# A change to a kernel

A Trainium2 kernel in Tile for eight cores. Each change is traced through the code before it is run; then its result is given, and at the end why.

## The reference

~~~python
import numpy as np
import jax
import jax.numpy as jnp
def _softmax(x, axis=-1):
    return jax.nn.softmax(x, axis=axis)
def _gelu(x):
    return jax.nn.gelu(x, approximate=True)
def _silu(x):
    return jax.nn.silu(x)
def _sigmoid(x):
    return jax.nn.sigmoid(x)
def _layernorm(x, axis=-1, eps=1e-05):
    m = jnp.mean(x, axis=axis, keepdims=True)
    v = jnp.var(x, axis=axis, keepdims=True)
    return (x - m) / jnp.sqrt(v + eps)
def _scatter_add(tgt, idx, src, axis=0):
    return tgt.at[idx].add(src)
def _segment_sum(src, seg, n):
    return jax.ops.segment_sum(src, seg, n)
kernel_name = 'mk_prb_d1_jaxref_r8_9037d1'
def setup_float32(seed: int=0):
    np.random.seed(seed)
    _w = jnp.asarray
    def _L0_attn_setup():
        import jax, jax.numpy as jnp
        import numpy as np
        EMBED_DIM = 128
        NUM_HEADS = 16
        HEAD_DIM = EMBED_DIM // NUM_HEADS
        BATCH = 2
        SEQ = 256
        NEG_INF = float('-inf')
        key = jax.random.key(0)
        k1, k2, k3, k4, k5 = jax.random.split(key, 5)
        return {'query': jax.random.normal(k1, (BATCH, SEQ, EMBED_DIM), dtype=jnp.float32), 'key': jax.random.normal(k2, (BATCH, SEQ, EMBED_DIM), dtype=jnp.float32), 'value': jax.random.normal(k3, (BATCH, SEQ, EMBED_DIM), dtype=jnp.float32), 'in_proj_weight': jax.random.normal(k4, (3 * EMBED_DIM, EMBED_DIM), dtype=jnp.float32) * (1.0 / np.sqrt(EMBED_DIM)), 'out_proj_weight': jax.random.normal(k5, (EMBED_DIM, EMBED_DIM), dtype=jnp.float32) * (1.0 / np.sqrt(EMBED_DIM))}
    _L0_attn_in = _L0_attn_setup()
    def _L0_ffn_setup():
        import jax, jax.numpy as jnp
        import numpy as np
        H, I, E_ROUTED, TOP_K = (128, 352, 7, 2)
        B, S = (4, 256)
        def _expert(h, g, u, d):
            return jnp.einsum('...i,hi->...h', jax.nn.silu(h @ g.T) * (h @ u.T), d)
        key = jax.random.key(0)
        ks = jax.random.split(key, 10)
        sc = 0.02
        return {'x': jax.random.normal(ks[0], (B, S, H), dtype=jnp.float32), 'sg': jax.random.normal(ks[1], (I, H), dtype=jnp.float32) * sc, 'su': jax.random.normal(ks[2], (I, H), dtype=jnp.float32) * sc, 'sd': jax.random.normal(ks[3], (H, I), dtype=jnp.float32) * sc, 'rg': jax.random.normal(ks[4], (E_ROUTED, I, H), dtype=jnp.float32) * sc, 'ru': jax.random.normal(ks[5], (E_ROUTED, I, H), dtype=jnp.float32) * sc, 'rd': jax.random.normal(ks[6], (E_ROUTED, H, I), dtype=jnp.float32) * sc, 'wr': jax.random.normal(ks[7], (E_ROUTED, H), dtype=jnp.float32) * sc, 'rb': jnp.zeros((E_ROUTED,), dtype=jnp.float32)}
    _L0_ffn_in = _L0_ffn_setup()
    _d = {'L0_attn_query': _L0_attn_in['query'], 'L0_attn_key': _L0_attn_in['key'], 'L0_attn_value': _L0_attn_in['value'], 'L0_attn_in_proj_weight': _L0_attn_in['in_proj_weight'], 'L0_attn_out_proj_weight': _L0_attn_in['out_proj_weight'], 'L0_ffn_sg': _L0_ffn_in['sg'], 'L0_ffn_su': _L0_ffn_in['su'], 'L0_ffn_sd': _L0_ffn_in['sd'], 'L0_ffn_rg': _L0_ffn_in['rg'], 'L0_ffn_ru': _L0_ffn_in['ru'], 'L0_ffn_rd': _L0_ffn_in['rd'], 'L0_ffn_wr': _L0_ffn_in['wr'], 'L0_ffn_rb': _L0_ffn_in['rb']}
    _x0 = _d['L0_attn_query']
    _d['L0_attn_query'] = jax.random.normal(jax.random.fold_in(jax.random.key(0), 1), (16, 256, 128), dtype=_x0.dtype)
    del _x0
    return _d
def reference_float32(L0_attn_query, L0_attn_key, L0_attn_value, L0_attn_in_proj_weight, L0_attn_out_proj_weight, L0_ffn_sg, L0_ffn_su, L0_ffn_sd, L0_ffn_rg, L0_ffn_ru, L0_ffn_rd, L0_ffn_wr, L0_ffn_rb):
    def _L0_attn_ref(query, key, value, in_proj_weight, out_proj_weight):
        import jax, jax.numpy as jnp
        import numpy as np
        EMBED_DIM = 128
        NUM_HEADS = 16
        HEAD_DIM = EMBED_DIM // NUM_HEADS
        BATCH = 2
        SEQ = 256
        NEG_INF = float('-inf')
        B, T, E = query.shape
        H, D = (NUM_HEADS, HEAD_DIM)
        projected = jnp.einsum('bte,fe->btf', query, in_proj_weight)
        packed = projected.reshape(B, T, 3, H, D).transpose(0, 3, 2, 1, 4)
        q, k, v = (packed[:, :, 0], packed[:, :, 1], packed[:, :, 2])
        q = q / jnp.sqrt(jnp.asarray(D, dtype=q.dtype))
        attention = jnp.einsum('bhtd,bhkd->bhtk', q, k)
        qpos = jnp.arange(T)[:, None]
        kpos = jnp.arange(T)[None, :]
        mask = jnp.where(qpos - kpos >= 0, 0.0, NEG_INF).astype(attention.dtype)
        attention = attention + mask[None, None]
        activation = jax.nn.softmax(attention, axis=-1)
        x = jnp.einsum('bhtk,bhkd->bhtd', activation, v)
        x = x.transpose(0, 2, 1, 3).reshape(B, T, E)
        out = jnp.einsum('bte,fe->btf', x, out_proj_weight)
        return out
    def _L0_ffn_ref(x, sg, su, sd, rg, ru, rd, wr, rb):
        import jax, jax.numpy as jnp
        import numpy as np
        H, I, E_ROUTED, TOP_K = (128, 352, 7, 2)
        B, S = (4, 256)
        def _expert(h, g, u, d):
            return jnp.einsum('...i,hi->...h', jax.nn.silu(h @ g.T) * (h @ u.T), d)
        shared_out = _expert(x, sg, su, sd)
        logits = x @ wr.T + rb
        probs = jax.nn.softmax(logits, axis=-1)
        scores, idx = jax.lax.top_k(probs, TOP_K)
        scores = scores / scores.sum(axis=-1, keepdims=True)
        w = jnp.sum(scores[..., None] * jax.nn.one_hot(idx, E_ROUTED, dtype=x.dtype), axis=-2)
        out = shared_out
        for e in range(E_ROUTED):
            out = out + w[..., e:e + 1] * _expert(x, rg[e], ru[e], rd[e])
        return out
    x = L0_attn_query
    xn = _layernorm(x, axis=-1)
    x = x + _L0_attn_ref(xn, L0_attn_key, L0_attn_value, L0_attn_in_proj_weight, L0_attn_out_proj_weight) + _L0_ffn_ref(xn, L0_ffn_sg, L0_ffn_su, L0_ffn_sd, L0_ffn_rg, L0_ffn_ru, L0_ffn_rd, L0_ffn_wr, L0_ffn_rb)
    return x
_drawn_inputs = setup_float32
def setup_float32(seed=0):
    import zlib
    import numpy as np
    out = dict(_drawn_inputs(seed))
    spreads = {'L0_ffn_rb': (0.0, 0.8)}
    factors = {'L0_ffn_sg': 5.812,
     'L0_ffn_su': 5.644,
     'L0_ffn_sd': 5.678,
     'L0_ffn_rg': 8.0,
     'L0_ffn_ru': 8.0,
     'L0_ffn_rd': 8.0,
     'L0_ffn_wr': 8.0}
    for name, (base, spread) in spreads.items():
        noise = np.random.default_rng([zlib.crc32(name.encode()), seed]).standard_normal(out[name].shape)
        drawn = base * np.exp(spread * noise) if base else spread * noise
        out[name] = jnp.asarray(drawn.astype(out[name].dtype))
    for name, factor in factors.items():
        out[name] = (out[name] * factor).astype(out[name].dtype)
    return out
def setup_inputs():
    return {k: jnp.asarray(v).astype(jnp.bfloat16) for k, v in setup_float32(0).items()}
def reference(**inputs):
    out = reference_float32(**{k: v.astype(jnp.float32) for k, v in inputs.items()})
    return jax.tree.map(lambda v: v.astype(jnp.bfloat16), out)
~~~

## The kernel

This version passes the check below.

~~~python
from contextlib import ExitStack
import concourse.bass as bass
import concourse.tile as tile
from concourse import mybir
from concourse.libnrt import PhysicalAddress, logical_to_physical_core_id
from concourse.replica_groups import get_dma_mask_from_physical
F32 = mybir.dt.float32
BF16 = mybir.dt.bfloat16
U32 = mybir.dt.uint32
ACT = mybir.ActivationFunctionType
OP = mybir.AluOpType
AX = mybir.AxisListType
PSUM = bass.MemoryType.PSUM
EPS = 1e-5
NEG = -1e30
H = 128
I = 352
SAFE = 1e17
E = 7
T = 512
NCH = 22
EARLY = [0, 1, 2, 5, 8, 13, 16, 19]
def input_shard_spec():
    return {"L0_attn_query": (("core_a", "core_b", "hbm"), None, None)}
def segments(c):
    out, lo = [], c * 128
    while lo < (c + 1) * 128:
        e = lo // I
        hi = min((c + 1) * 128, (e + 1) * I)
        p, n = lo - c * 128, hi - lo
        while n:
            s = 128 if (p == 0 and n == 128) else 64 if (p % 64 == 0 and n >= 64) else 32
            out.append((p, s, e))
            p += s
            n -= s
        lo = hi
    return out
def kernel(tc: tile.TileContext, ins: dict, outs: list) -> None:
    nc = tc.nc
    query = ins["L0_attn_query"]
    out = outs[0]
    ctx = ExitStack()
    with ctx:
        const = ctx.enter_context(tc.tile_pool(name="const", bufs=1))
        sb = ctx.enter_context(tc.tile_pool(name="sb", bufs=2))
        dram = ctx.enter_context(tc.tile_pool(name="dram", bufs=1, space=bass.MemoryType.DRAM))
        ps = ctx.enter_context(tc.tile_pool(name="ps", bufs=1, space=PSUM))
        def wide_psum(shape, dtype, name):
            return ps.tile(shape, dtype, name=name, tag="s", bufs=2)
        def small_psum(shape, dtype, name):
            return ps.tile(shape, dtype, name=name, tag="w", bufs=3)
        hand = ctx.enter_context(ExitStack())
        hand.enter_context(tc.manual_schedule())
        x_sb = const.tile([128, 4, H], BF16, name="x_sb")
        xq = query[:, :, :].rearrange("b (p t) h -> b p t h", t=2)
        nc.sync.dma_start(x_sb[:, 0:2, :], xq[0])
        nc.scalar.dma_start(x_sb[:, 2:4, :], xq[1])
        nc.scalar.preload_act_table_set("natural_log_exp_and_others")
        ident = const.tile([128, 128], BF16, name="ident")
        nc.gpsimd.memset(ident[:], 0.0)
        nc.gpsimd.affine_select(ident[:], ident[:], [[-1, 128]], OP.not_equal, 1.0, base=0, channel_multiplier=1)
        wr_sb = const.tile([E, H], BF16, name="wr_sb")
        nc.gpsimd.dma_start(wr_sb[:], ins["L0_ffn_wr"][:, :])
        rb_bc = const.tile([128, E], BF16, name="rb_bc")
        nc.gpsimd.dma_start(rb_bc[:], ins["L0_ffn_rb"][:].unsqueeze(0).to_broadcast([128, E]))
        d_sb = const.tile([128, 8, I], BF16, name="d_sb")
        aT = const.tile([128, 4, 128], BF16, name="aT")
        gT = const.tile([128, 1, 8 * I], BF16, name="gT")
        uT = const.tile([128, 1, 8 * I], BF16, name="uT")
        dT = const.tile([128, NCH, H], BF16, name="dT")
        w_sb = const.tile([128, 4, H], BF16, name="w_sb")
        nc.sync.dma_start(w_sb[:, 0:3, :], ins["L0_attn_in_proj_weight"][:, :].rearrange("(a p) h -> p a h", p=128))
        nc.scalar.dma_start(w_sb[:, 3, :], ins["L0_attn_out_proj_weight"][:, :])
        nc.sync.dma_start(d_sb[:, 1:8, :], ins["L0_ffn_rd"][:, :, :].rearrange("e h i -> h e i"))
        nc.scalar.dma_start(d_sb[:, 0, :], ins["L0_ffn_sd"][:, :])
        nc.sync.dma_start_transpose(uT[:, :, 0:I], ins["L0_ffn_su"][:, :])
        nc.sync.dma_start_transpose(uT[:, :, I : 8 * I], ins["L0_ffn_ru"][:, :, :].rearrange("e i h -> (e i) h"))
        nc.sync.dma_start_transpose(gT[:, :, 0:I], ins["L0_ffn_sg"][:, :])
        nc.sync.dma_start_transpose(gT[:, :, I : 8 * I], ins["L0_ffn_rg"][:, :, :].rearrange("e i h -> (e i) h"))
        nc.sync.dma_start_transpose(dT[:], d_sb[:].rearrange("p e i -> p (e i)"))
        eps = const.tile([128, 1], F32, name="eps")
        nc.vector.memset(eps[:], EPS)
        ones = const.tile([128, 128], BF16, name="ones")
        nc.vector.memset(ones[:], 1.0)
        lg = const.tile([128, 4, 8], F32, name="lg")
        nc.vector.memset(lg[:], -3e38)
        warm = const.tile([128, T], BF16, name="warm")
        nc.vector.memset(warm[:], 0.0)
        od_t = {0: ps.tile([128, T], F32, name="od", tag="od")}
        def spin(n):
            for _ in range(n):
                nc.tensor.matmul(od_t[0][:], warm[:, 0:128], warm[:], start=True, stop=True)
        spin(4)
        vx = const.tile([128, 16, 4, 40], BF16, name="vx")
        nc.vector.memset(vx[:], 0.0)
        vx_f = vx[:].rearrange("p a b c -> p a (b c)")
        hm = const.tile([128, 4], F32, name="hm")
        nc.vector.tensor_reduce(hm[:], ident[:].rearrange("p (g j d) -> p j g d", g=4, j=4), AX.XY, OP.add)
        onesx = const.tile([128, 4, 40], BF16, name="onesx")
        nc.gpsimd.memset(onesx[:], 0.0)
        nc.gpsimd.memset(onesx[:, :, 0:8], 1.0)
        onesx_f = onesx[:].rearrange("p a b -> p (a b)")
        sel = const.tile([8, 8, 128], BF16, name="sel")
        nc.gpsimd.memset(sel[:], 0.0)
        nc.gpsimd.affine_select(sel[:], sel[:], [[-1, 8], [0, 128]], OP.not_equal, 1.0, base=0, channel_multiplier=1)
        iota = const.tile([128, 8], F32, name="iota")
        nc.gpsimd.iota(iota[:], [[1, 8]], base=0, channel_multiplier=0, allow_small_or_imprecise_dtypes=True)
        st = const.tile([128, 4, 6], F32, name="st")
        mv = const.tile([128, 4, 2], F32, name="mv")
        rstd = const.tile([128, 4], F32, name="rstd")
        xn = const.tile([128, 4, H], BF16, name="xn")
        xT = const.tile([128, 4, 128], BF16, name="xT")
        xa = const.tile([128, 2, 256], BF16, name="xa")
        kT = const.tile([128, 2, 256], BF16, name="kT")
        qT = const.tile([128, 2, 256], BF16, name="qT")
        km = const.tile([128, 4, 2, 256], BF16, name="km")
        wrT = const.tile([128, E], BF16, name="wrT")
        xa_f = xa[:].rearrange("h b n -> h (b n)")
        for b in range(2):
            tt = slice(2 * b, 2 * b + 2)
            for t in (2 * b, 2 * b + 1):
                nc.vector.bn_stats(st[:, t, :], x_sb[:, t, :])
            for t in (2 * b, 2 * b + 1):
                nc.vector.bn_aggr(mv[:, t, :], st[:, t, :])
            nc.scalar.activation(rstd[:, tt], mv[:, tt, 1], ACT.Ln, bias=eps[:])
            nc.scalar.activation(rstd[:, tt], rstd[:, tt], ACT.Exp, scale=-0.5)
        px = [None, None]
        for b in range(2):
            px[b] = wide_psum([128, 2, 128], BF16, "px")
            for t in range(2):
                nc.tensor.transpose(px[b][:, t, :], x_sb[:, 2 * b + t, :], ident[:])
            nc.scalar.copy(xT[:, 2 * b : 2 * b + 2, :], px[b][:])
        pa = small_psum([128, 4, 128], BF16, "pa")
        for t in range(4):
            nc.tensor.transpose(pa[:, t, :], w_sb[:, t, :], ident[:])
        nc.scalar.copy(aT[:], pa[:])
        spin(1)
        for t in range(4):
            nc.vector.tensor_scalar(
                xn[:, t, :], x_sb[:, t, :], mv[:, t, 0:1], rstd[:, t : t + 1], OP.subtract, OP.mult
            )
        def transposed(b):
            pt = small_psum([128, 2, 128], BF16, "pt")
            for t in range(2):
                nc.tensor.transpose(pt[:, t, :], xn[:, 2 * b + t, :], ident[:])
            nc.vector.tensor_copy(xa[:, b, :].rearrange("h (p t) -> h t p", t=2), pt[:])
        def project(b):
            pk = small_psum([128, 256], F32, "pk")
            nc.tensor.matmul(pk[:], aT[:, 1, :], xa[:, b, :], start=True, stop=True)
            pq = small_psum([128, 256], F32, "pq")
            nc.tensor.matmul(pq[:], aT[:, 0, :], xa[:, b, :], start=True, stop=True)
            return pk, pq
        def keys(b, pk):
            nc.vector.tensor_copy(kT[:, b, :], pk[:])
        def queries(b, pq):
            if b == 0:
                nc.scalar.mul(qT[:, b, :], pq[:], 8.0**-0.5)
            else:
                nc.vector.tensor_scalar(qT[:, b, :], pq[:], 8.0**-0.5, None, OP.mult)
        def masked(b, j):
            nc.vector.tensor_scalar(km[:, j, b, :], kT[:, b, :], hm[:, j : j + 1], None, OP.mult)
        def values(b):
            pv = small_psum([128, 2, 128], F32, "pv")
            for kb in range(2):
                nc.tensor.matmul(
                    pv[:, kb, :], xa[:, b, 128 * kb : 128 * kb + 128], aT[:, 2, :], start=True, stop=True
                )
            nc.vector.tensor_copy(
                vx[:, 8 * b : 8 * b + 8, :, 0:8], pv[:].rearrange("p t (g j d) -> p (t g) j d", g=4, j=4)
            )
        attnT = const.tile([128, 2, 256], BF16, name="attnT")
        steps = [(b, j, gp) for b in range(2) for j in range(4) for gp in range(2)]
        s_t, p_t = {}, {}
        def scores(i):
            b, j, gp = steps[i]
            s = s_t[i] = wide_psum([128, 2, 512], F32, "s")
            for kb in range(2):
                for gi in range(2):
                    g = 2 * gp + gi
                    r = slice(32 * g, 32 * g + 32)
                    o = slice(0, 256) if kb == 0 else slice(256, 384)
                    nc.tensor.matmul(
                        s[:, gi, o], km[r, j, b, 128 * kb : 128 * kb + 128], qT[r, b, 128 * kb : 256],
                        start=True, stop=True,
                    )
        def soft(i):
            pT = p_t[i] = sb.tile([128, 2, 384], BF16, name="pT", bufs=6)
            nc.scalar.activation(pT[:], s_t.pop(i)[:, :, 0:384], ACT.Exp)
            causal(pT)
        def causal(pT):
            dg = pT[:].rearrange("p g (a c) -> p g a c", a=3)[:, :, 0:3:2, :]
            nc.gpsimd.affine_select(
                dg, dg, [[0, 2], [0, 2], [1, 128]], OP.is_ge, 0.0, base=0, channel_multiplier=-1
            )
        def weighted(b, j):
            pair = [p_t.pop(8 * b + 2 * j + gp) for gp in range(2)]
            w = slice(32 * j, 32 * j + 32)
            blend(
                od_t[b], b, pair, lambda t: vx_f[:, t, w], onesx_f[:, w],
                lambda oi, kb: oi == 0 and kb == 0 and j == 0, j == 3,
            )
        def blend(od, b, pair, v, o, first, last):
            for oi in range(2):
                for kb in range(2):
                    for g in range(4):
                        cols = slice(0, 256) if kb == 0 else slice(256, 384)
                        o0 = oi * 256 + kb * 128
                        nc.tensor.matmul(
                            od[32 * g : 32 * g + 32, o0 : oi * 256 + 256], o if oi else v((2 * b + kb) * 4 + g),
                            pair[g // 2][:, g % 2, cols], start=first(oi, kb), stop=last, skip_group_check=True,
                        )
        def norm(b):
            od = od_t[b]
            rd = rq[:, b, :]
            nc.scalar.activation(rd, od[:, 256:512], ACT.Ln)
            nc.scalar.activation(rd, rd, ACT.Exp, scale=-1.0)
            nc.vector.tensor_tensor(attnT[:, b, :], od[:, 0:256], rd, OP.mult)
        rq = const.tile([128, 2, 256], F32, name="rq")
        def norm_part(k):
            od = od_t[1]
            nc.vector.reciprocal(rq[:, 1, 64 * k : 64 * k + 64], od[:, 256 + 64 * k : 320 + 64 * k])
            if k == 3:
                nc.vector.tensor_tensor(attnT[:, 1, :], od[:, 0:256], rq[:, 1, :], OP.mult)
        fine = const.tile([128, 2], BF16, name="fine")
        junk = const.tile([128, T], BF16, name="junk")
        count = const.tile([1, 1], mybir.dt.int32, name="count")
        rq_f = rq[:].rearrange("p b n -> p (b n)")
        def test(k):
            nc.vector.tensor_scalar(
                junk[:], rq_f, (SAFE, 1.0 / SAFE)[k], None, (OP.is_le, OP.is_ge)[k], OP.min,
                accum_out=fine[:, k : k + 1],
            )
        def tally():
            pc = small_psum([1, 1], F32, "pc")
            for k in range(2):
                nc.tensor.matmul(pc[:], ones[:, 0:1], fine[:, k : k + 1], start=(k == 0), stop=(k == 1))
            nc.vector.tensor_copy(count[:], pc[:])
        def exact():
            keep = sb.tile([128, 128], BF16, name="keep")
            nc.gpsimd.memset(keep[:], 0.0)
            nc.gpsimd.affine_select(keep[:], keep[:], [[-1, 128]], OP.is_ge, NEG, base=0, channel_multiplier=1)
            ods = [ps.tile([128, T], F32, name="od", tag="od"), small_psum([128, T], F32, "ode")]
            for od in ods:
                nc.tensor.matmul(od[:], warm[:, 0:128], warm[:], start=True, stop=True)
            with tc.For_i(0, 4) as j:
                kc = sb.tile([128, 2, 256], BF16, name="kc")
                vc = sb.tile([128, 16, 32], BF16, name="vc")
                oc = sb.tile([128, 32], BF16, name="oc")
                nc.vector.tensor_copy(kc[:], km[:, bass.ds(j, 1), :, :].rearrange("p o b n -> p (o b) n"))
                nc.vector.tensor_copy(vc[:], vx_f[:, :, bass.ds(j * 32, 32)])
                nc.vector.tensor_copy(oc[:], onesx_f[:, bass.ds(j * 32, 32)])
                nm = sb.tile([128, 4, 4], F32, name="nm")
                nmb = sb.tile([128, 4, 4], BF16, name="nmb")
                for t in range(4):
                    b, nk = t // 2, 128 * (t % 2 + 1)
                    for gp in range(2):
                        s = wide_psum([128, 2, 512], F32, "s")
                        for gi in range(2):
                            r = slice(64 * gp + 32 * gi, 64 * gp + 32 * gi + 32)
                            nc.tensor.matmul(
                                s[:, gi, 0:nk], qT[r, b, nk - 128 : nk], kc[r, b, 0:nk],
                                start=True, stop=False, skip_group_check=True,
                            )
                            nc.tensor.matmul(
                                s[:, gi, nk - 128 : nk], ident[:], keep[:],
                                start=False, stop=True, skip_group_check=True,
                            )
                        nc.vector.tensor_reduce(
                            nm[:, t, 2 * gp : 2 * gp + 2], s[:, :, 0:nk], AX.X, OP.max, negate=True
                        )
                nc.vector.tensor_copy(nmb[:], nm[:])
                pn = small_psum([4, 4, 128], BF16, "pn")
                for t in range(4):
                    nc.tensor.transpose(pn[:, t, :], nmb[:, t, :], ident[:])
                nmT = sb.tile([4, 2, 256], BF16, name="nmT")
                nc.vector.tensor_copy(nmT[:].rearrange("g b n -> g (b n)"), pn[:].rearrange("g t p -> g (t p)"))
                for b in range(2):
                    pair = []
                    for gp in range(2):
                        s = wide_psum([128, 2, 512], F32, "s")
                        for gi in range(2):
                            g = 2 * gp + gi
                            r = slice(32 * g, 32 * g + 32)
                            for kb in range(2):
                                o = slice(0, 256) if kb == 0 else slice(256, 384)
                                nc.tensor.matmul(
                                    s[:, gi, o], kc[r, b, 128 * kb : 128 * kb + 128], qT[r, b, 128 * kb : 256],
                                    start=(kb == 0), stop=False, skip_group_check=True,
                                )
                                nc.tensor.matmul(
                                    s[:, gi, o], sel[0:4, g, :], nmT[:, b, 128 * kb : 256],
                                    start=False, stop=(kb == 1), skip_group_check=True,
                                )
                        pT = sb.tile([128, 2, 384], BF16, name="pT", bufs=6)
                        nc.scalar.activation(pT[:], s[:, :, 0:384], ACT.Exp)
                        causal(pT)
                        pair.append(pT)
                    blend(ods[b], b, pair, lambda t: vc[:, t, :], oc[:], lambda oi, kb: False, True)
            for b in range(2):
                nc.vector.reciprocal(rq[:, b, :], ods[b][:, 256:512])
                nc.vector.tensor_tensor(attnT[:, b, :], ods[b][:, 0:256], rq[:, b, :], OP.mult)
        tmp = const.tile([128, 4, E], F32, name="tmp")
        top = const.tile([128, 4, 8], F32, name="top")
        idx = const.tile([128, 4, 8], U32, name="idx")
        idf = const.tile([128, 4, 2], F32, name="idf")
        ex = const.tile([128, 4, 8], F32, name="ex")
        m1 = const.tile([128, 4, 8], F32, name="m1")
        m2 = const.tile([128, 4, 8], F32, name="m2")
        sm = const.tile([128, 4], F32, name="sm")
        wt = const.tile([128, 4, 8], BF16, name="wt")
        wTs = const.tile([8, T], BF16, name="wTs")
        xw = const.tile([128, E, T], BF16, name="xw")
        wb = const.tile([128, 4, T], BF16, name="wb")
        w_dram = dram.tile([4, T], BF16, name="w_dram")
        iob = iota[:].unsqueeze(1).to_broadcast([128, 4, 8])
        ls = const.tile([128, 5, E], F32, name="ls")
        def logits():
            pl = small_psum([128, 5, E], F32, "pl")
            nc.tensor.matmul(pl[:, 4, :], ones[:], wrT[:], start=True, stop=True)
            for t in range(4):
                nc.tensor.matmul(pl[:, t, :], xT[:, t, :], wrT[:], start=True, stop=True)
            nc.vector.tensor_copy(ls[:], pl[:])
        wide = [128, 4, E]
        full = [128, 4, 8]
        tt = nc.vector.tensor_tensor
        def best():
            for t in range(4):
                nc.vector.max(top[:, t, :], lg[:, t, :])
        def place():
            for t in range(4):
                nc.vector.max_index(idx[:, t, :], top[:, t, :], lg[:, t, :])
        def gap():
            tt(ex[:], lg[:], top[:, :, 0:1].to_broadcast(full), OP.subtract)
        def grow():
            nc.scalar.activation(ex[:], ex[:], ACT.Exp)
        def twins():
            tt(m1[:], iob, idf[:, :, 0:1].to_broadcast(full), OP.is_equal)
            tt(m2[:], iob, idf[:, :, 1:2].to_broadcast(full), OP.is_equal)
        route = [
            lambda: None,
            lambda: tt(tmp[:], ls[:, 4:5, :].to_broadcast(wide), mv[:, :, 0:1].to_broadcast(wide), OP.mult),
            lambda: tt(tmp[:], ls[:, 0:4, :], tmp[:], OP.subtract),
            lambda: tt(tmp[:], tmp[:], rstd[:].unsqueeze(2).to_broadcast(wide), OP.mult),
            lambda: tt(lg[:, :, 0:E], tmp[:], rb_bc[:].unsqueeze(1).to_broadcast(wide), OP.add),
            best,
            gap,
            place,
            lambda: nc.vector.tensor_copy(idf[:], idx[:, :, 0:2]),
            twins,
            lambda: tt(m1[:], m1[:], m2[:], OP.add),
            lambda: tt(ex[:], ex[:], m1[:], OP.mult),
            lambda: nc.vector.tensor_reduce(sm[:], ex[:], AX.X, OP.add),
            lambda: nc.vector.reciprocal(sm[:], sm[:]),
            lambda: tt(wt[:], ex[:], sm[:].unsqueeze(2).to_broadcast(full), OP.mult),
        ]
        def spread():
            pwt = small_psum([8, 4, 128], BF16, "pwt")
            for t in range(4):
                nc.tensor.transpose(pwt[:, t, :], wt[:, t, :], ident[:])
            nc.vector.tensor_copy(wTs[:].rearrange("e (b p t) -> e b t p", b=2, t=2), pwt[:].rearrange("e (b t) p -> e b t p", b=2))
            nc.sync.dma_start(w_dram[:], wTs[3:E, :])
            src = w_dram[:].rearrange("(o e) n -> o (e n)", o=1).to_broadcast([128, 4 * T])
            nc.sync.dma_start(wb[:].rearrange("p e n -> p (e n)"), src)
        def scale(e):
            pb = small_psum([128, T], F32, "pb")
            nc.tensor.matmul(pb[:], sel[:, e, :], wTs[:], start=True, stop=True)
            nc.vector.tensor_tensor(xw[:, e, :], xa_f, pb[:], OP.mult)
        def up(dst, c, cols):
            for p, n, e in segments(c):
                rhs = xa_f[:, cols] if e == 0 else xw[:, e - 1, cols]
                nc.tensor.matmul(dst[p : p + n, :], uT[:, 0, c * 128 + p : c * 128 + p + n], rhs, start=True, stop=True)
        u_sb = const.tile([128, len(EARLY), T], BF16, name="u_sb")
        def early_up(k):
            pu = small_psum([128, T], F32, "pu")
            up(pu[:], EARLY[k], slice(0, T))
            nc.vector.tensor_copy(u_sb[:, k, :], pu[:])
        def spread_scale(e):
            nc.vector.tensor_tensor(xw[:, e, :], xa_f, wb[:, e - 3, :], OP.mult)
        def run(*fs):
            for f in fs:
                f()
        transposed(0)
        pw = small_psum([128, 8], BF16, "pw")
        nc.tensor.transpose(pw[:, 0:E], wr_sb[:], ident[0:E, 0:E])
        nc.vector.tensor_copy(wrT[:], pw[:, 0:E])
        spin(1)
        pk, pq = project(0)
        keys(0, pk)
        queries(0, pq)
        logits()
        spin(1)
        run(route[0])
        masked(0, 0)
        run(route[1])
        scores(0)
        scores(1)
        values(0)
        spin(1)
        run(route[2])
        masked(0, 1)
        run(route[3])
        masked(0, 2)
        run(route[4])
        soft(0)
        transposed(1)
        spin(2)
        run(route[5], route[6])
        masked(0, 3)
        run(route[7])
        scores(2)
        soft(1)
        grow()
        pk, pq = project(1)
        run(route[8])
        keys(1, pk)
        run(route[9])
        queries(1, pq)
        run(route[10])
        masked(1, 0)
        run(route[11])
        masked(1, 1)
        run(route[12])
        masked(1, 2)
        run(route[13])
        masked(1, 3)
        run(route[14])
        scores(3)
        soft(2)
        spin(3)
        weighted(0, 0)
        fill = {
            3: [lambda: values(1)],
            4: [lambda: early_up(0), spread],
            5: [lambda: early_up(1)],
            6: [lambda: scale(0)],
            7: [lambda: scale(1)],
            8: [lambda: early_up(2)],
            9: [lambda: scale(2)],
            10: [lambda: early_up(3)],
            11: [lambda: early_up(4)],
            13: [lambda: spread_scale(3), lambda: spread_scale(4), lambda: early_up(5)],
            14: [lambda: spread_scale(5)],
            15: [lambda: spread_scale(6), lambda: early_up(6)],
        }
        for i in range(3, 16):
            if i + 1 < 16:
                scores(i + 1)
            if i == 10:
                norm(0)
                od_t[1] = ps.tile([128, T], F32, name="od", tag="od")
            soft(i)
            run(*fill.get(i, []))
            if i in (4, 6, 8, 14):
                weighted(*steps[i - 2][:2])
            if i in (11, 12):
                weighted(1, i - 11)
        late = nc.gpsimd.nop()
        out_sb = const.tile([128, 4, H], BF16, name="out_sb")
        yT = const.tile([128, T], BF16, name="yT")
        groups = [[0, 1, 3, 4], [2, 5, 6, 7], [8, 9, 10, 11], [13, 12, 14, 15], [16, 17, 18], [19, 20, 21]]
        work = [(b, cs) for b in range(2) for cs in groups]
        y_t, sg_t = {}, {}
        def gate(i):
            b, cs = work[i]
            n = len(cs)
            cols = slice(256 * b, 256 * b + 256)
            pg = wide_psum([128, 4, 256], F32, "pg")
            for k, c in enumerate(cs):
                nc.tensor.matmul(pg[:, k, :], gT[:, 0, c * 128 : (c + 1) * 128], xa[:, b, :], start=True, stop=True)
            sg = sg_t[i] = sb.tile([128, 4, 256], BF16, name="sg")
            nc.scalar.activation(sg[:, 0:n, :], pg[:, 0:n, :], ACT.Silu)
        h_t = {}
        def mix(i):
            b, cs = work[i]
            n = len(cs)
            cols = slice(256 * b, 256 * b + 256)
            sg = sg_t.pop(i)
            hT = h_t[i] = sb.tile([128, 4, 256], BF16, name="hT", bufs=3)
            m = sum(c in EARLY for c in cs)
            k0 = EARLY.index(cs[0])
            nc.gpsimd.tensor_tensor(hT[:, 0:m, :], sg[:, 0:m, :], u_sb[:, k0 : k0 + m, cols], OP.mult)
            for k in range(m, n, 2):
                w = min(2, n - k)
                put = small_psum([128, 2, 256], F32, "put")
                for q in range(w):
                    up(put[:, q, :], cs[k + q], cols)
                nc.vector.tensor_tensor(hT[:, k : k + w, :], sg[:, k : k + w, :], put[:, 0:w, :], OP.mult)
        def down(i):
            b, cs = work[i]
            hT = h_t.pop(i)
            if cs[0] == 0:
                if b == 0:
                    y_t[0] = small_psum([128, 2, 256], F32, "y")
            y = y_t[0][:, b, :]
            for k, c in enumerate(cs):
                nc.tensor.matmul(y, dT[:, c, :], hT[:, k, :], start=(c == 0), stop=(b == 1 and c == groups[-1][-1]))
            if b == 1 and cs[0] == 8:
                project_out(b)
            if b == 1 and cs is groups[-1]:
                finish(b)
        def project_out(b):
            nc.tensor.matmul(y_t[0][:, b, :], aT[:, 3, :], attnT[:, b, :], start=False, stop=(b == 0))
        def finish(b):
            cols = slice(256 * b, 256 * b + 256)
            nc.vector.tensor_copy(yT[:, cols], y_t[0][:, b, :])
            po = small_psum([128, 2, H], BF16, "po")
            for t in range(2):
                nc.tensor.transpose(po[:, t, :], yT[:, 256 * b + t : 256 * b + 256 : 2], ident[:])
            nc.vector.tensor_tensor(out_sb[:, 2 * b : 2 * b + 2, :], po[:], x_sb[:, 2 * b : 2 * b + 2, :], OP.add)
        gate(0)
        early_up(7)
        weighted(1, 3)
        for i in range(len(work)):
            if i + 1 < len(work):
                gate(i + 1)
            mix(i)
            if 0 <= i < 4:
                norm_part(i)
            if i in (4, 5):
                test(i - 4)
            if i > 0:
                down(i - 1)
            if i == 6:
                tally()
                with tc.If(nc.values_load(count[:]) < 256):
                    exact()
                    nc.scalar.preload_act_table_set("silu_and_others")
                project_out(0)
                finish(0)
        down(len(work) - 1)
        hand.close()
        recv = [const.tile([128, 8, 2 * H], BF16, name=f"recv{b}") for b in range(2)]
        o_view = out[:, :, :].rearrange("(r b) (p t) h -> b p r (t h)", b=2, t=2)
        for b in range(2):
            nc.scalar.dma_start(o_view[b][:, 0, :], out_sb[:, 2 * b : 2 * b + 2, :].rearrange("p t h -> p (t h)"))
        tc.hold_ready_signals([list(range(8))], late.ins)
        with tc.collective(replica_groups=[list(range(8))], shared_outs=[r[:] for r in recv], sems=2) as cc:
            for arm in tc.SwitchCoreId([mybir.EngineType.Pool, mybir.EngineType.SP], n=128):
                rank = arm.logical % 8
                base = arm.logical - rank
                phys = [logical_to_physical_core_id(base + r) for r in range(8)]
                masks = [0] + [get_dma_mask_from_physical(phys[r], phys[0]) for r in range(1, 8)]
                for b in range(2):
                    if rank == 0:
                        if b == 0:
                            cc.wait_entry_barrier(synchronizes=[r[:] for r in recv])
                        cc.wait_inc(cc.sems[b], sum(bin(m).count("1") for m in masks), acquire=[recv[b][:]])
                        nc.sync.dma_start(o_view[b][:, 1:8, :], recv[b][:, 1:8, :])
                    else:
                        pa = PhysicalAddress.from_phys(phys[0], node_id=arm.node_id_4)
                        cc.remote_dma(
                            recv[b][:, rank, :], out_sb[:, 2 * b : 2 * b + 2, :].rearrange("p t h -> p (t h)"),
                            remote_sem=cc.sems[b], pid=pa.pnc, routing_id=pa.rid, dma_engine_mask=masks[rank],
                        )
~~~

## The check

Each version is built for the chip and then run in the instruction-level simulator with its race detector on. The run must end, and the outputs must be finite and agree with the reference within bounds. A version can fail by a data race, a semaphore race, a deadlock, NaN or inf, wrong values, a read of memory that it has not written, or a refusal by the build. The simulator fills memory that was never written with NaN and refuses most reads of bytes that still belong to an earlier tile. Tile gives a tile its slot at its first write; tiles of one tag take their slots in the order in which the code first writes them, while other ready work may be reordered; a deadlock over slots is found when the kernel is built.

## Change 1, to the kernel above

~~~diff
--- before.py
+++ after.py
@@ -15,7 +15,10 @@
 NEG = -1e30
 H = 128
 I = 352
-SAFE = 1e17
+CLAMP = 6.375
+SHIFT = -40.0
+TINY = 1e-35
+SAFE = 1e30
 E = 7
 T = 512
 NCH = 22
@@ -96,6 +99,16 @@
         vx_f = vx[:].rearrange("p a b c -> p a (b c)")
         hm = const.tile([128, 4], F32, name="hm")
         nc.vector.tensor_reduce(hm[:], ident[:].rearrange("p (g j d) -> p j g d", g=4, j=4), AX.XY, OP.add)
+        hc = const.tile([128, 2, 4], F32, name="hc")
+        for k in range(2):
+            nc.vector.tensor_scalar(hc[:, k, :], hm[:], (CLAMP, -CLAMP)[k], None, OP.mult)
+        shift = const.tile([128, 1], F32, name="shift")
+        nc.gpsimd.memset(shift[:], SHIFT)
+        tiny = const.tile([128, 1], F32, name="tiny")
+        nc.gpsimd.memset(tiny[:], TINY)
+        limit = const.tile([128, 4], F32, name="limit")
+        nc.gpsimd.memset(limit[:], CLAMP)
+        nc.gpsimd.memset(limit[:, 2:3], SAFE)
         onesx = const.tile([128, 4, 40], BF16, name="onesx")
         nc.gpsimd.memset(onesx[:], 0.0)
         nc.gpsimd.memset(onesx[:, :, 0:8], 1.0)
@@ -151,14 +164,16 @@
             nc.tensor.matmul(pq[:], aT[:, 0, :], xa[:, b, :], start=True, stop=True)
             return pk, pq
         def keys(b, pk):
-            nc.vector.tensor_copy(kT[:, b, :], pk[:])
+            if b == 0:
+                nc.scalar.copy(kT[:, b, :], pk[:])
+            else:
+                nc.vector.tensor_copy(kT[:, b, :], pk[:])
         def queries(b, pq):
-            if b == 0:
-                nc.scalar.mul(qT[:, b, :], pq[:], 8.0**-0.5)
-            else:
-                nc.vector.tensor_scalar(qT[:, b, :], pq[:], 8.0**-0.5, None, OP.mult)
+            nc.vector.tensor_scalar(qT[:, b, :], pq[:], CLAMP, -CLAMP, OP.min, OP.max)
         def masked(b, j):
-            nc.vector.tensor_scalar(km[:, j, b, :], kT[:, b, :], hm[:, j : j + 1], None, OP.mult)
+            nc.vector.tensor_scalar(
+                km[:, j, b, :], kT[:, b, :], hc[:, 0, j : j + 1], hc[:, 1, j : j + 1], OP.min, OP.max
+            )
         def values(b):
             pv = small_psum([128, 2, 128], F32, "pv")
             for kb in range(2):
@@ -185,7 +200,7 @@
                     )
         def soft(i):
             pT = p_t[i] = sb.tile([128, 2, 384], BF16, name="pT", bufs=6)
-            nc.scalar.activation(pT[:], s_t.pop(i)[:, :, 0:384], ACT.Exp)
+            nc.scalar.activation(pT[:], s_t.pop(i)[:, :, 0:384], ACT.Exp, bias=shift[:], scale=8.0**-0.5)
             causal(pT)
         def causal(pT):
             dg = pT[:].rearrange("p g (a c) -> p g a c", a=3)[:, :, 0:3:2, :]
@@ -212,41 +227,55 @@
         def norm(b):
             od = od_t[b]
             rd = rq[:, b, :]
-            nc.scalar.activation(rd, od[:, 256:512], ACT.Ln)
+            nc.scalar.activation(rd, od[:, 256:512], ACT.Ln, bias=tiny[:])
             nc.scalar.activation(rd, rd, ACT.Exp, scale=-1.0)
             nc.vector.tensor_tensor(attnT[:, b, :], od[:, 0:256], rd, OP.mult)
         rq = const.tile([128, 2, 256], F32, name="rq")
         def norm_part(k):
             od = od_t[1]
-            nc.vector.reciprocal(rq[:, 1, 64 * k : 64 * k + 64], od[:, 256 + 64 * k : 320 + 64 * k])
+            if k == 0:
+                nc.vector.tensor_scalar(rq[:, 1, :], od[:, 256:512], TINY, None, OP.max)
+            part = rq[:, 1, 64 * k : 64 * k + 64]
+            nc.vector.reciprocal(part, part)
             if k == 3:
                 nc.vector.tensor_tensor(attnT[:, 1, :], od[:, 0:256], rq[:, 1, :], OP.mult)
-        fine = const.tile([128, 2], BF16, name="fine")
-        junk = const.tile([128, T], BF16, name="junk")
+        peak = const.tile([128, 3], F32, name="peak")
+        bad = const.tile([128, 3], BF16, name="bad")
         count = const.tile([1, 1], mybir.dt.int32, name="count")
-        rq_f = rq[:].rearrange("p b n -> p (b n)")
+        flat = "p b n -> p (b n)"
         def test(k):
-            nc.vector.tensor_scalar(
-                junk[:], rq_f, (SAFE, 1.0 / SAFE)[k], None, (OP.is_le, OP.is_ge)[k], OP.min,
-                accum_out=fine[:, k : k + 1],
-            )
+            src = (qT, kT, rq)[k][:].rearrange(flat)
+            nc.vector.tensor_reduce(peak[:, k : k + 1], src, AX.X, OP.max, apply_absolute_value=True)
         def tally():
+            nc.vector.tensor_tensor(bad[:], peak[:], limit[:, 0:3], OP.is_ge)
             pc = small_psum([1, 1], F32, "pc")
-            for k in range(2):
-                nc.tensor.matmul(pc[:], ones[:, 0:1], fine[:, k : k + 1], start=(k == 0), stop=(k == 1))
+            for k in range(3):
+                nc.tensor.matmul(pc[:], ones[:, 0:1], bad[:, k : k + 1], start=(k == 0), stop=(k == 2))
             nc.vector.tensor_copy(count[:], pc[:])
         def exact():
             keep = sb.tile([128, 128], BF16, name="keep")
             nc.gpsimd.memset(keep[:], 0.0)
             nc.gpsimd.affine_select(keep[:], keep[:], [[-1, 128]], OP.is_ge, NEG, base=0, channel_multiplier=1)
+            keepT = sb.tile([128, 128], BF16, name="keepT")
+            nc.gpsimd.memset(keepT[:], 0.0)
+            nc.gpsimd.affine_select(keepT[:], keepT[:], [[1, 128]], OP.is_ge, NEG, base=0, channel_multiplier=-1)
+            pick = sb.tile([128, 4, 128], BF16, name="pick")
+            nc.vector.tensor_copy(pick[:], ident[:, 0:4].unsqueeze(2).to_broadcast([128, 4, 128]))
             ods = [ps.tile([128, T], F32, name="od", tag="od"), small_psum([128, T], F32, "ode")]
+            qx = sb.tile([128, 2, 256], BF16, name="qx")
+            for b in range(2):
+                pq = wide_psum([128, 256], F32, "pq")
+                nc.tensor.matmul(pq[:], aT[:, 0, :], xa[:, b, :], start=True, stop=True)
+                nc.vector.tensor_scalar(qx[:, b, :], pq[:], 8.0**-0.5, None, OP.mult)
             for od in ods:
                 nc.tensor.matmul(od[:], warm[:, 0:128], warm[:], start=True, stop=True)
             with tc.For_i(0, 4) as j:
                 kc = sb.tile([128, 2, 256], BF16, name="kc")
                 vc = sb.tile([128, 16, 32], BF16, name="vc")
                 oc = sb.tile([128, 32], BF16, name="oc")
-                nc.vector.tensor_copy(kc[:], km[:, bass.ds(j, 1), :, :].rearrange("p o b n -> p (o b) n"))
+                hj = sb.tile([128, 1], F32, name="hj")
+                nc.vector.tensor_copy(hj[:], hm[:, bass.ds(j, 1)])
+                nc.vector.tensor_scalar(kc[:], kT[:], hj[:], None, OP.mult)
                 nc.vector.tensor_copy(vc[:], vx_f[:, :, bass.ds(j * 32, 32)])
                 nc.vector.tensor_copy(oc[:], onesx_f[:, bass.ds(j * 32, 32)])
                 nm = sb.tile([128, 4, 4], F32, name="nm")
@@ -258,7 +287,7 @@
                         for gi in range(2):
                             r = slice(64 * gp + 32 * gi, 64 * gp + 32 * gi + 32)
                             nc.tensor.matmul(
-                                s[:, gi, 0:nk], qT[r, b, nk - 128 : nk], kc[r, b, 0:nk],
+                                s[:, gi, 0:nk], qx[r, b, nk - 128 : nk], kc[r, b, 0:nk],
                                 start=True, stop=False, skip_group_check=True,
                             )
                             nc.tensor.matmul(
@@ -272,8 +301,9 @@
                 pn = small_psum([4, 4, 128], BF16, "pn")
                 for t in range(4):
                     nc.tensor.transpose(pn[:, t, :], nmb[:, t, :], ident[:])
-                nmT = sb.tile([4, 2, 256], BF16, name="nmT")
-                nc.vector.tensor_copy(nmT[:].rearrange("g b n -> g (b n)"), pn[:].rearrange("g t p -> g (t p)"))
+                nmT = sb.tile([128, 2, 256], BF16, name="nmT")
+                nc.vector.memset(nmT[:], 0.0)
+                nc.vector.tensor_copy(nmT[0:4, :, :].rearrange("g b n -> g (b n)"), pn[:].rearrange("g t p -> g (t p)"))
                 for b in range(2):
                     pair = []
                     for gp in range(2):
@@ -284,16 +314,19 @@
                             for kb in range(2):
                                 o = slice(0, 256) if kb == 0 else slice(256, 384)
                                 nc.tensor.matmul(
-                                    s[:, gi, o], kc[r, b, 128 * kb : 128 * kb + 128], qT[r, b, 128 * kb : 256],
+                                    s[:, gi, o], kc[r, b, 128 * kb : 128 * kb + 128], qx[r, b, 128 * kb : 256],
                                     start=(kb == 0), stop=False, skip_group_check=True,
                                 )
                                 nc.tensor.matmul(
-                                    s[:, gi, o], sel[0:4, g, :], nmT[:, b, 128 * kb : 256],
+                                    s[:, gi, o], pick[:, g, :], nmT[:, b, 128 * kb : 256],
+                                    start=False, stop=False, skip_group_check=True,
+                                )
+                                nc.tensor.matmul(
+                                    s[:, gi, 256 * kb : 256 * kb + 128], ident[:], keepT[:],
                                     start=False, stop=(kb == 1), skip_group_check=True,
                                 )
                         pT = sb.tile([128, 2, 384], BF16, name="pT", bufs=6)
                         nc.scalar.activation(pT[:], s[:, :, 0:384], ACT.Exp)
-                        causal(pT)
                         pair.append(pT)
                     blend(ods[b], b, pair, lambda t: vc[:, t, :], oc[:], lambda oi, kb: False, True)
             for b in range(2):
@@ -516,13 +549,13 @@
             mix(i)
             if 0 <= i < 4:
                 norm_part(i)
-            if i in (4, 5):
-                test(i - 4)
+            if i in (1, 2, 4):
+                test(i // 2)
             if i > 0:
                 down(i - 1)
             if i == 6:
                 tally()
-                with tc.If(nc.values_load(count[:]) < 256):
+                with tc.If(nc.values_load(count[:]) > 0):
                     exact()
                     nc.scalar.preload_act_table_set("silu_and_others")
                 project_out(0)
~~~

### Trace

1. Hunks in order.
 - Constants: CLAMP 6.375, SHIFT -40, TINY 1e-35, SAFE 1e30.
 - New const tiles hc [128,2,4], shift, tiny and limit [128,4].
 - `keys(0)` moves to the scalar engine. `queries` clamps and no longer scales. `masked` clamps with two pointer scalars.
 - `soft` gains bias and scale.
 - `norm` gains a Ln bias. `norm_part(0)` copies od with a floor, then reciprocals run in place.
 - fine and junk go; peak and bad come. `test` and `tally` are rewritten.
 - `exact`: new sb tiles keepT, pick, qx and hj; two extra tag "s" tiles; nmT grows to 128 partitions; the mask moves to a matmul and `causal` goes.
 - Loop: `test` runs at i = 1, 2, 4, and the branch becomes `> 0`.

2. Who writes the new small tiles? hc comes from `hm[:]` times ±6.375 on the vector engine, right after the reduce that fills hm. shift, tiny and limit come from gpsimd memsets over all 128 partitions. limit is filled with 6.375, then column 2 with 1e30, so `limit[:, 0:3]` is [6.375, 6.375, 1e30]. The Trainium skill's GPSIMD page warns about a Pool instruction reading partitions that another core wrote. Here the second memset writes the same core's own partitions and reads nothing. All bytes are written before use.

3. Does the masked clamp still zero the other heads? For hm = 0, hc is 0 and -0: min(k, 0) is at most 0, and the max with -0 gives 0. For hm = 1 the result is k clamped to ±6.375. Both pointer scalars are F32, which satisfies the same-dtype rule in the Trainium skill's DVE scalar-operand page. kT, hc and km all start at partition 0. The products are right.

4. Does the move of `keys(0)` to the scalar queue close a slot cycle? Before the change the scalar engine emptied pq of batch 0 and the vector engine emptied pk; now they swap. Tag "w" has 3 slots: pt, pw, pk, then pq takes pt's, pl takes pw's, and the next, pv, takes pk's, which the scalar copy frees. That copy waits only for the projection matmul. On its queue only xT, aT and the statistics activations stand before it, and none needs pv. The vector engine's pq read likewise waits only for its matmul. No cycle.

5. Is the score scaled exactly once? The scores are clamped q times clamped k, and `activation(..., bias=shift[:], scale=8.0**-0.5)` supplies 1/sqrt(8). The scalar engine computes func(scale*in + bias), so the exponent is s/sqrt(8) - 40. Its upper bound is 8·6.375²/2.828 = 115, less 40 = 75, and exp(75) is about 3.7e32. Over 256 keys that is about 1e35, under 3.4e38, and multiplied by values of a few units it is still finite. The upper triangle is finite before affine_select zeroes it.

6. Can a denominator be too small? Layer-normed inputs and weights of spread 1/sqrt(128) give q and k of spread about 1, so scores are a few units. One visible key with score -8 gives exp(-48), about 1e-21. bf16 holds that, and TINY is negligible beside it. The constant factor exp(-40) cancels in od/denominator. rq near 1e17 to 1e21 times od near 1e-17 is an ordinary fp32 number. If every term underflows, Ln(1e-35) gives rq of 1e35, above 1e30 and therefore flagged. The Trainium skill does not give a Ln input range; values here lie far from fp32's ends.

7. norm_part: k = 0 reads `od[:, 256:512]` after `weighted(1, 3)`, floors it and stores all 256 columns of `rq[:, 1, :]`. Then columns 0:64 are inverted in place. k = 1 takes 64:128, k = 2 takes 128:192, and k = 3 takes 192:256 and then multiplies. Each column is inverted once. These are same-engine read-after-write accesses on tiles, which Tile tracks.

8. Are tests run too early? i = 1: 1//2 = 0, qT. i = 2: 1, kT. i = 4: 2, rq, after norm_part(3) at i = 3 and norm(0) at step 10. All three peak columns exist before `tally` at i = 6. qT saturates at 6.375, exactly representable in bf16, so is_ge catches a clamped q. kT is stored unclamped, so any altered k is at least 6.375 in magnitude and is caught.

9. Does the count mean the right thing? bad holds 0 or 1. The three matmuls, start at k = 0 and stop at k = 2, sum the 128 partitions of each column. Zero skips `exact`, matching `> 0`. The largest total, 384, is exact in fp32. The reduce takes bf16 into F32 with max, so no low-precision sum is made. If the data exceeds 6.375 the exact branch is merely entered.

10. The exact branch's slots. The two pq tiles use tag "s": 1 KiB each in a 4 KiB slot, two slots. gate(7)'s pg is released by its Silu, already issued. The loop allocates 8 + 4 tiles per trip, and the two more beforehand are each released by their vector read. In tag "w", y and ode stay live, while pc is released and pn takes the third slot. PSUM stays at 4 + 3 + 1 = 8 banks. SBUF grows by under 6 KiB, far from full.

11. Exact arithmetic. qx is the unclamped scaled query. kc is kT times hj, where hj is copied from hm column j in the same trip. nmT is zeroed on 128 partitions, then rows 0:4 are filled. `pick[p, g, :]` is 1 only for p = g, so the matmul adds row g of nmT. No uninitialised row meets a zero weight.

12. The mask. keepT keeps 0 where query - key >= 0 and otherwise holds -1e30, with keys on partitions. The destinations 0:128 and 256:384 are the diagonal blocks of kb = 0 and 1. For each gi, start is set only at kb = 0; the PSUM page says this clears the whole bank's bits, so the first kb = 1 matmul overwrites 256:384 and later ones add. Exp then gives 0 above the diagonal, so dropping `causal` loses nothing.

13. Row tiles: the K = 32 score matmul is followed by full K = 128 matmuls into the same bank. The full-height operand needs the row group the earlier one used, where the old four-row operand sat in row group 0. No added pair has disjoint row groups. Two gi values lie in different banks.

14. Nothing found survives. The riskiest new access is the in-place rq sequence feeding `test(2)`, closed by norm_part(3) preceding i = 4; the widest numeric risk is exp(75), closed by the bound in step 5. The forecast is a pass, with residual doubt over builder handling of the new operands.

Verdict before the run: it passes the check (chance of passing: 87 in 100).

### Result

The version passed the check.

## Why change 1 passed

A near version produced NaN or inf:

~~~text
concourse.bass_interp.WorkerFailure: Worker process crashed during simulation: 1 (exit code 1), 2 (exit code 1), 3 (exit code 1), 4 (exit code 1), 5 (exit code 1), 6 (exit code 1), 7 (exit code 1), 8 (exit code 1)
Worker 1 raised bass_rust.NonfiniteError: dt.float32@s_247_set:[[1024, 128], [512, 2], [1, 384]]_acted has 7213 nonfinite elements, 7.337443033854167%
(The other workers' errors are in this exception's `raised`, and on stderr.)
~~~

From that version to this one (the hunks that bear on the fault; 7 others are left out):

~~~diff
--- before.py
+++ after.py
@@ -16,5 +16,8 @@
 H = 128
 I = 352
-SAFE = 1e17
+CLAMP = 6.375
+SHIFT = -40.0
+TINY = 1e-35
+SAFE = 1e30
 E = 7
 T = 512
@@ -97,4 +100,14 @@
         hm = const.tile([128, 4], F32, name="hm")
         nc.vector.tensor_reduce(hm[:], ident[:].rearrange("p (g j d) -> p j g d", g=4, j=4), AX.XY, OP.add)
+        hc = const.tile([128, 2, 4], F32, name="hc")
+        for k in range(2):
+            nc.vector.tensor_scalar(hc[:, k, :], hm[:], (CLAMP, -CLAMP)[k], None, OP.mult)
+        shift = const.tile([128, 1], F32, name="shift")
+        nc.gpsimd.memset(shift[:], SHIFT)
+        tiny = const.tile([128, 1], F32, name="tiny")
+        nc.gpsimd.memset(tiny[:], TINY)
+        limit = const.tile([128, 4], F32, name="limit")
+        nc.gpsimd.memset(limit[:], CLAMP)
+        nc.gpsimd.memset(limit[:, 2:3], SAFE)
         onesx = const.tile([128, 4, 40], BF16, name="onesx")
         nc.gpsimd.memset(onesx[:], 0.0)
@@ -152,12 +165,14 @@
             return pk, pq
         def keys(b, pk):
-            nc.vector.tensor_copy(kT[:, b, :], pk[:])
+            if b == 0:
+                nc.scalar.copy(kT[:, b, :], pk[:])
+            else:
+                nc.vector.tensor_copy(kT[:, b, :], pk[:])
         def queries(b, pq):
-            if b == 0:
-                nc.scalar.mul(qT[:, b, :], pq[:], 8.0**-0.5)
-            else:
-                nc.vector.tensor_scalar(qT[:, b, :], pq[:], 8.0**-0.5, None, OP.mult)
+            nc.vector.tensor_scalar(qT[:, b, :], pq[:], CLAMP, -CLAMP, OP.min, OP.max)
         def masked(b, j):
-            nc.vector.tensor_scalar(km[:, j, b, :], kT[:, b, :], hm[:, j : j + 1], None, OP.mult)
+            nc.vector.tensor_scalar(
+                km[:, j, b, :], kT[:, b, :], hc[:, 0, j : j + 1], hc[:, 1, j : j + 1], OP.min, OP.max
+            )
         def values(b):
             pv = small_psum([128, 2, 128], F32, "pv")
@@ -186,5 +201,5 @@
         def soft(i):
             pT = p_t[i] = sb.tile([128, 2, 384], BF16, name="pT", bufs=6)
-            nc.scalar.activation(pT[:], s_t.pop(i)[:, :, 0:384], ACT.Exp, scale=60.0)
+            nc.scalar.activation(pT[:], s_t.pop(i)[:, :, 0:384], ACT.Exp, bias=shift[:], scale=8.0**-0.5)
             causal(pT)
         def causal(pT):
~~~

The place most likely to break is the exponential in `soft`. The near version computes `ACT.Exp, scale=60.0` over unclamped scores. An fp32 exponential overflows above about 88.7, so any score above about 1.48 becomes inf. The message names the activated read of an `s` tile, [128, 2, 384]. Its 7213 nonfinite elements out of 98304 are the stated 7.337%, about the tail expected above 1.48 for scores of spread near 1.

Here `bias=shift[:], scale=8.0**-0.5` replaces that scale. `queries` bounds q by `CLAMP, -CLAMP`, and `masked` bounds k through `hc`, zero outside one head. Eight products give at most 8·6.375² = 325.1; times 0.3536 that is 114.95, less 40 about 75. The exponential is near 3.6e32, and 256 of them near 9e34, below 3.4e38.

The shift cancels in the ratio, and `TINY` keeps the logarithm and reciprocal off zero. Clamped or vanishing rows are caught by `test` and sent to `exact()`. The rule is fp32 range applied to the code, with the Trainium skill's `func(scale * in + bias)`. That the shift alone would suffice on these inputs was not run.

On a chip. No chip run of this version is shown, and a pass in the simulator leaves that open.

The trace in hindsight. Step 5 decided it: scale applied once, exponent at most about 75, sum finite. Steps 8 and 9 correctly close the guard: q, k and `rq` are complete at i = 1, 2 and 4, and 384 is the largest count.

Step 4 says "On its queue only xT, aT and the statistics activations stand before it". Three `nc.scalar.dma_start` calls and `preload_act_table_set` stand there too; none needs `pv`, so no cycle follows. Its rotation also leaves out `pa`, whose slot `pk` takes, though the later takers are right. Step 9 says "The reduce takes bf16 into F32"; that holds for `qT` and `kT`, but `test(2)` reads `rq`, which is F32, and the conclusion that no low-precision sum is made stands.

The pass settles the doubt over builder handling of the new operands. It does not show whether `exact()` executed, so steps 11 to 13 rest on the code.

To carry over. When a softmax drops or changes its stabilising scale, bound the largest exponent from the clamps, scale and bias, then the sum over keys, against the fp32 limit. Check too that each clamp or floor is flagged to the exact path after its data is complete.
